# A change to a kernel

A Trainium2 kernel in raw Bass. Each change is traced through the code before it is run; then its result is given, and at the end why.

## The inputs

The reference program's inputs, by name, type and shape:

~~~text
x: float32 [2, 2048, 512]
condB_tauraws: float32 [2]
cond_256: float32 [2, 128]
condB_bn2: float32 [2]
cond_1024: float32 [2, 512]
itok_B_0_30: int32 [2]
itok_B_0_8: int32 [2]
itok_B_0_7: int32 [2]
L0_cond_tau_ctx: float32 []
L0_cond_Wg: float32 [512, 1024]
L0_cond_bg: float32 [512]
L0_cond_Wn1: float32 [128, 512]
L0_cond_bn1: float32 [128]
L0_cond_Wsoma: float32 [512, 512]
L0_cond_bsoma: float32 [512]
L0_cond_Wtemp: float32 [512, 512]
L0_cond_btemp: float32 [512]
L0_cond_Wout: float32 [512, 512]
L0_cond_gamma: float32 [512]
L0_cond_beta: float32 [512]
L1_cond_W: float32 [32, 512, 512]
L1_cond_b: float32 [32, 512]
L2_cond_W1: float32 [10, 512, 128]
L2_cond_b1: float32 [10, 128]
L2_cond_W2: float32 [10, 128, 512]
L2_cond_b2: float32 [10, 512]
L2_cond_gamma: float32 [10, 512]
L2_cond_beta: float32 [10, 512]
L3_cond_weight: float32 [8, 512, 512]
L3_cond_bias: float32 [8, 512]
~~~

## The kernel

This version passes the check below. Parts that the changes do not touch are left out, as marked.

~~~python
from contextlib import ExitStack
import concourse.bass as bass
from concourse import mybir
P = 128
BLK = 512
ALU = mybir.AluOpType
ACT = mybir.ActivationFunctionType
F32 = mybir.dt.float32
F32R = mybir.dt.float32r
I32 = mybir.dt.int32
EPS = 1e-5
def after(engine, semaphore, count):
    if not isinstance(count, int) or count > 0:
        engine.wait_ge(semaphore, count)
def residual_chain_kernel(nc: bass.Bass, t: dict, out: bass.AP):
    B, SEQ, E = t["x"].shape
    NC = E // P
    NBLK = B * SEQ // BLK
    PER_SEQ = SEQ // BLK
    TILES = BLK // P
    D = t["condB_tauraws"].shape[0]
    H = t["L0_cond_Wn1"].shape[0]
    A = t["L2_cond_W1"].shape[2]
    assert NC == 4 and TILES == 4 and D == 2 and B == 2 and H == P and A == P and NBLK == 8
# ... lines 25 to 30 stand in the diff
        def sem(name):
            return ctx.enter_context(nc.semaphore(name))
        wg_h, wg_l = sb("wg_h", [P, 2 * NC, E], F32R), sb("wg_l", [P, 2 * NC, E], F32R)
        ws_h, ws_l = sb("ws_h", [P, NC, E], F32R), sb("ws_l", [P, NC, E], F32R)
# ... lines 35 to 41 stand in the diff
        ctx_t = sb("ctx_t", [P, 2, BLK])
        c_h, c_l = sb("c_h", [P, NC, BLK], F32R), sb("c_l", [P, NC, BLK], F32R)
        h1 = sb("h1", [P, BLK])
        h_h, h_l = sb("h_h", [P, BLK], F32R), sb("h_l", [P, BLK], F32R)
        mod = sb("mod", [P, D, BLK])
        soma = sb("soma", [P, NC, BLK])
        gate = sb("gate", [P, 2, BLK])
        t_h, t_l = sb("t_h", [P, NC, BLK], F32R), sb("t_l", [P, NC, BLK], F32R)
        s_h, s_l = sb("s_h", [P, NC, BLK], F32R), sb("s_l", [P, NC, BLK], F32R)
        stage_a = sb("stage_a", [P, 4, E])
# ... lines 52 to 63 stand in the diff
        w_blend = sb("w_blend", [P, D, NC])
        taus = sb("taus", [P, 1 + D])
        alpha = sb("alpha", [P, 1 + D])
        carry = sb("carry", [P, 1 + D, NC])
# ... lines 68 to 74 left out
        l2names = ["b1", "lb1", "b2", "gamma2", "beta2", "b1b2", "beta_b2"]
        seq = {n: sb("seq_" + n, [P, B, NC]) for n in l2names}
        idx = sb("idx", [1, 8], I32)
        pt = [ctx.enter_context(nc.psum_tensor(f"pt{i}", [P, 512], F32)) for i in range(2)]
        pc = [ctx.enter_context(nc.psum_tensor(f"pc{i}", [P, 512], F32)) for i in range(2)]
# ... lines 80 to 91 stand in the diff
        w_turned = sem("w_turned")
        w_hi = sem("w_hi")
        w_lo = sem("w_lo")
        tx_done, h1_mm, soma_mm, mod_mm, z_mm, wt_mm, wo_mm = (
            sem(n) for n in ("tx_done", "h1_mm", "soma_mm", "mod_mm", "z_mm", "wt_mm", "wo_mm"))
        xcopy, ctx_hi, h1_gelu, h1_hi, soma_g, mod_t, z_t, weighed, temp_hi, gate_t, s_hi = (
            sem(n) for n in ("xcopy", "ctx_hi", "h1_gelu", "h1_hi", "soma_g", "mod_t", "z_t",
                             "weighed", "temp_hi", "gate_t", "s_hi"))
        xlo, ctx_scan, ctx_carry, ctx_lo, h1_lo, s_prod, s_lo, gated, prods, traces, tr_carry = (
            sem(n) for n in ("xlo", "ctx_scan", "ctx_carry", "ctx_lo", "h1_lo", "s_prod", "s_lo",
# ... lines 102 to 104 left out
        pool_step, ln_rstd = sem("pool_step"), sem("ln_rstd")
        y_in = [sem(f"y_in{s}") for s in range(2)]
        out_done = [sem(f"out_done{s}") for s in range(2)]
        (ty_done, l1_mm, tn_done, w1_mm, xx_mm, l3_mm) = (
            sem(n) for n in ("ty_done", "l1_mm", "tn_done", "w1_mm", "xx_mm", "l3_mm"))
        (y_hi, x2_hi, x2_all, relu_done, hid_hi, n2_act, n2_dve, x3_hi) = (
            sem(n) for n in ("y_hi", "x2_hi", "x2_all", "relu_done", "hid_hi", "n2_act", "n2_dve", "x3_hi"))
        (y_lo, x2_lo, hid_lo, ln2_stats, ln2_mv, x3_sum, x3_lo, out_ready) = (
            sem(n) for n in ("y_lo", "x2_lo", "hid_lo", "ln2_stats", "ln2_mv", "x3_sum", "x3_lo",
                             "out_ready"))
        ln2_rstd = sem("ln2_rstd")
# ... lines 116 to 123 stand in the diff
            if b == 0:
# ... lines 125 to 133 left out
        def l1_chunk(b, k):
            return l1_raw[b][k // 2][:, k % 2, :]
# ... lines 136 to 168 left out
        def _(sp):
            def load_weight(n):
                _, src, raw = L0W[n]
# ... lines 172 to 176 left out
            def load_x(i, j):
# ... lines 178 to 182 left out
                if isinstance(i, int) and i == NBLK:
                    sp.wait_ge(x1_out[j % 2], (j // 2 + 1) * 16)
                    src = tile_of(x1_tiles, 0, j)
                else:
                    src = tile_of(x_tiles, i, j)
                sp.dma_start(x_tok[:, j % 2, :], src).then_inc(x_in[j % 2], 16)
# ... lines 189 to 194 stand in the diff
            for j in range(TILES):
                load_x(0, j)
            load_weight(0)
            load_weight(1)
# ... lines 199 to 216 stand in the diff
                load_x(i + 1, 3)
                store_x1(j, 0)
# ... lines 219 to 234 stand in the diff
            which = [sp.value_load(idx[0:1, n:n + 1], min_val=0, max_val=m)
                     for n, m in enumerate([31, 31, 9, 9, 7, 7])]
            def cat(b):
                return which[b]
            def lang(b):
                return which[2 + b]
            def subj(b):
                return which[4 + b]
            def cols_of(src, n):
# ... lines 244 to 253 stand in the diff
            def load_l2(b):
                sp.dma_start(l2_raw[b][:, 0, :].rearrange("p (k a) -> p k a", k=NC),
                             t["L2_cond_W1"][bass.ds(lang(b), 1)].rearrange(
                                 "a (k p) h -> p (a k) h", p=P)).then_inc(l2_in[b], 16)
                sp.dma_start(l2_raw[b][:, 1, :], t["L2_cond_W2"][bass.ds(lang(b), 1)].rearrange(
                    "a p o -> (a p) o")).then_inc(l2_in[b], 16)
            def load_l3(b):
                sp.dma_start(l3_raw, t["L3_cond_weight"][bass.ds(subj(b), 1)].rearrange(
                    "a (k p) c -> p (a k) c", p=P)).then_inc(l3_in[b], 16)
# ... lines 263 to 269 stand in the diff
                else:
# ... lines 271 to 275 left out
            def first_weights():
                for done in (ctx_hi, ctx_lo, ctx_carry):
                    sp.wait_ge(done, NBLK * NC)
# ... lines 279 to 285 stand in the diff
            sp.wait_ge(s_prod, NBLK * NC)
            load_l2(0)
            for s in range(2):
# ... lines 289 to 296 stand in the diff
            load_again(NBLK - 1, 3)
            load_y(1, 2)
            load_y(1, 3)
            store_x1(NBLK - 1, 2)
# ... lines 301 to 315 stand in the diff
                sp.wait_ge(l3_turned, 2 * NC)
# ... lines 317 to 340 left out
        def _(pool):
            nc.gpsimd.memset(ident[:, :], 0.0).then_inc(pool_step, 1)
            pool.wait_ge(pool_step, 1)
            nc.gpsimd.affine_select(out=ident[:, :], in_=ident[:, :], compare_op=ALU.not_equal, fill=1.0,
# ... lines 345 to 354 stand in the diff
            for c, value in ((eps, EPS), (minus_half, -0.5), (minus_three, -3.0), (half, 0.5)):
                nc.gpsimd.memset(c, value).then_inc(pool_step, 1)
            pool.wait_ge(pool_step, 5)
            def inv_sqrt(tiles, at):
                n = tiles.stop - tiles.start
                v, y, q = newton[:, 0, 0:n], newton[:, 1, 0:n], newton[:, 2, 0:n]
                nc.gpsimd.tensor_tensor(v, mv[:, tiles, 1], eps[:, 0:n], ALU.add).then_inc(pool_step, 1)
# ... lines 362 to 364 left out
                nc.gpsimd.tensor_tensor(q, y, y, ALU.mult).then_inc(pool_step, 1)
# ... lines 366 to 373 left out
            def x_lo_part(i, k):
# ... lines 375 to 378 left out
                nc.gpsimd.tensor_tensor(x_l[:, :, tok], x_t[:, :, tok], x_h[:, :, tok].bitcast(F32),
                                        ALU.subtract).then_inc(xlo, 1)
            def norm_scale(j, k):
                pool.wait_ge(ln_mv, j * TILES + (k + 1))
# ... lines 383 to 391 stand in the diff
                x_lo_part(i + 1, 1)
                norm_scale(i - 1, 2)
# ... lines 394 to 399 stand in the diff
                    nc.gpsimd.tensor_tensor(chunk[:, o], chunk[:, o], ident[:, :], ALU.add).then_inc(eye, 1)
            def l1_residual(b):
                pool.wait_ge(l1_in[b], 32)
                add_eye([l1_chunk(b, q) for q in range(NC)], l1_eye)
            def l3_residual(b):
                pool.wait_ge(l3_in[b], 16)
                add_eye([l3_raw[:, q, :] for q in range(NC)], l3_eye)
            def linear_lo(b):
                wh, wl = l1_w(b)
                pool.wait_ge(l1_eye, (b + 1) * NC)
# ... lines 410 to 413 left out
            def adapter_lo(b):
                pool.wait_ge(l2_hi, b * 2 + 1)
                wh, wl = w1_w(b)
                nc.gpsimd.tensor_tensor(wl, l2_raw[b][:, 0, :].rearrange("p (k a) -> p k a", k=NC),
                                        wh.bitcast(F32), ALU.subtract).then_inc(l2_lo, 1)
                pool.wait_ge(l2_hi, b * 2 + 2)
                wh, wl = w2_w(b)
                nc.gpsimd.tensor_tensor(wl, l2_raw[b][:, 1, :], wh.bitcast(F32), ALU.subtract).then_inc(l2_lo, 1)
            second = 5 + NBLK * TILES * 6
            def norm2_scale(j):
                at = j * 8 + second
                pool.wait_ge(ln2_mv, j * TILES + TILES)
                nc.gpsimd.tensor_tensor(nbias[:, :], mv[:, :, 0], half, ALU.mult).then_inc(pool_step, 1)
                corr = inv_sqrt(slice(0, TILES), at + 1)
                nc.gpsimd.tensor_tensor(rstd[:, :], corr, minus_half, ALU.mult).then_inc(pool_step, 1)
# ... lines 429 to 434 stand in the diff
            linear_lo(0)
            norm_scale(NBLK - 2, 2)
# ... lines 437 to 446 stand in the diff
            l3_residual(1)
# ... lines 448 to 453 left out
        def _(pe):
            def product(acc, pairs, start=True, stop=True):
                n = len(pairs)
                for q, (ah, al, bh, bl) in enumerate(pairs):
                    nc.tensor.matmul(acc, ah, bh, start=start and q == 0, stop=False)
                    nc.tensor.matmul(acc, ah, bl, start=False, stop=False)
                    last = nc.tensor.matmul(acc, al, bh, start=False, stop=stop and q == n - 1)
                return last
            def turn(acc, sources, stop=True):
                for q, src in enumerate(sources):
                    last = nc.tensor.matmul(acc[:, q * P:(q + 1) * P], src, ident[:, :], is_transpose=True,
                                            start=(q == 0), stop=stop and (q == 3), skip_group_check=True)
                return last
            def out_cols(m):
                return slice(m * P, (m + 1) * P)
            def prepare(n, chunks):
                pe.wait_ge(weight_in[n], 16)
                raw = L0W[n][2]
                for k in chunks:
# ... lines 473 to 476 left out
                    pieces = ([raw[:, 0, out_cols(q)] for q in range(4)] if n == 0 else
                              [raw[:, q, out_cols(k)] for q in range(4)])
# ... lines 479 to 482 left out
            def turn_x(i, k):
                if isinstance(i, int) and i == 0:
# ... lines 485 to 492 stand in the diff
                turn(pt[k % 2], [src[:, out_cols(c)] for c in range(NC)]).then_inc(tx_done, 1)
            def h1_product(i):
                pe.wait_ge(xcopy, i * TILES + TILES)
                pe.wait_ge(xlo, i * TILES + TILES)
                product(pt[0][:, :], [(wn1_h[:, c, :], wn1_l[:, c, :], x_h[:, c, :], x_l[:, c, :])
                                      for c in range(NC)]).then_inc(h1_mm, 1)
            def soma_product(i, after_chunk=None):
                for m in range(NC):
                    if m >= 2:
                        pe.wait_ge(soma_g, i * NC + (m - 1))
                    else:
                        after(pe, z_t, i * NC + (m - 1))
                    o = out_cols(m)
                    product(pc[m % 2][:, :], [(ws_h[:, c, o], ws_l[:, c, o], x_h[:, c, :], x_l[:, c, :])
                                              for c in range(NC)]).then_inc(soma_mm, 1)
                    if after_chunk:
                        after_chunk(m)
# ... lines 510 to 517 stand in the diff
                        pe.wait_ge(soma_g, i * NC + (3 + m))
                    else:
                        pe.wait_ge(z_t, i * NC + (m - 1))
                    o = out_cols(m)
                    product(pc[m % 2][:, :],
# ... lines 523 to 534 left out
            def temp_product(j, halves=(0, 1)):
                def part(c, m):
# ... lines 537 to 541 left out
                    last = nc.tensor.matmul(pm[m][:, :], wt_l[:, c, o], t_h[:, c, :], start=False,
# ... lines 543 to 557 left out
            def out_product(j, k):
# ... lines 559 to 562 left out
                tok = out_cols(k)
                product(pm[k][:, :], [(s_h[:, c, tok], s_l[:, c, tok], wo_h[:, c, :], wo_l[:, c, :])
                                      for c in range(NC)]).then_inc(wo_mm, 1)
# ... lines 566 to 573 stand in the diff
                    turn_x(i + 1, k)
            pe.wait_ge(setup_done, 1)
# ... lines 576 to 579 left out
            ready(0)
# ... lines 581 to 587 stand in the diff
            turn_x(1, 0)
# ... lines 589 to 591 left out
            turn_x(1, 2)
# ... lines 593 to 602 stand in the diff
                out_product(0, k)
# ... lines 604 to 621 stand in the diff
                    pe.wait_ge(l3_hi, b * NC + k - 1)
                    pe.wait_ge(l3_lo, b * NC + k - 1)
                turn(bank, [l3_raw[:, q, out_cols(k)] for q in range(4)]).then_inc(l3_turned, 1)
            def turn_y(i, k, shared=False):
# ... lines 626 to 631 left out
                turn(pt[k % 2], [x_tok[:, k % 2, out_cols(c)] for c in range(NC)]).then_inc(ty_done, 1)
# ... lines 633 to 721 left out
            def last_step2(i, b):
# ... lines 723 to 736 left out
                for c in range(NC):
                    pe.wait_ge(x3_hi, i * NC + c + 1)
                    pe.wait_ge(x3_lo, i * NC + c + 1)
                    for k in range(TILES):
                        tok, bank = out_cols(k), l3_bank(i, k)
                        nc.tensor.matmul(bank[:, :], t_h[:, c, tok], wh[:, c, :], start=(c == 0), stop=False)
                        nc.tensor.matmul(bank[:, :], t_h[:, c, tok], wl[:, c, :], start=False, stop=False)
                        last = nc.tensor.matmul(bank[:, :], t_l[:, c, tok], wh[:, c, :], start=False,
# ... lines 745 to 756 stand in the diff
            out_product(NBLK - 1, 0)
            out_product(NBLK - 1, 1)
            turn_l3(0, 2, pt[0])
            turn_l3(0, 3, pt[1])
# ... lines 761 to 767 left out
            turn_y(1, 1)
# ... lines 769 to 779 stand in the diff
            with pe.Fori(2, PER_SEQ) as i:
                step2(i, 0, 0)
            pe.wait_ge(l1_hi, 2 * NC)
            pe.wait_ge(l1_lo, 2 * NC)
# ... lines 784 to 788 left out
        def _(act):
# ... lines 790 to 795 left out
            def copy_x(i, k):
# ... lines 797 to 801 left out
                src = pt[k % 2][:, :].rearrange("p (c q) -> p c q", c=NC)
                nc.scalar.activation(x_h[:, :, tok], src, ACT.Identity)
                nc.scalar.activation(x_t[:, :, tok], src, ACT.Identity).then_inc(xcopy, 1)
# ... lines 805 to 808 left out
                nc.scalar.activation(c_h[:, c, :], ctx_t[:, c % 2, :], ACT.Identity).then_inc(ctx_hi, 1)
# ... lines 810 to 818 stand in the diff
                after(act, s_lo, j * NC + (m - 1))
                nc.scalar.activation(gate[:, m % 2, :], pm[m][:, :], ACT.Tanh, bias=cols["btemp"][:, m:m + 1],
                                     scale=0.5).then_inc(gate_t, 1)
# ... lines 822 to 834 left out
            def soma_gelu(i, m):
                act.wait_ge(soma_mm, i * NC + (m + 1))
                after(act, s_prod, i * NC + (m - 3))
# ... lines 838 to 848 stand in the diff
                nc.scalar.activation(tr1[:, m % 2, :], pc[m % 2][:, :], ACT.Tanh, bias=cols["bg"][:, m:m + 1],
                                     scale=0.5).then_inc(z_t, 1)
            def weigh(i, m):
                act.wait_ge(traces, (i * NC + (m + 1)) * D)
                act.wait_ge(tr_carry, (i * NC + (m + 1)) * D)
                nc.scalar.activation(tr0[:, m % 2, :], tr0[:, m % 2, :], ACT.Identity,
                                     scale=w_blend[:, 0, m:m + 1]).then_inc(weighed, 1)
# ... lines 856 to 876 left out
            def step(i, first=False):
                gates(i - 1)
                hidden(i)
                soma_gelu(i, 0)
                context_hi(i, 0)
                soma_gelu(i, 1)
# ... lines 883 to 893 stand in the diff
                copy_x(0, k)
            prepare(0, [0])
            prepare(1, range(NC))
            act.wait_ge(consts_v, 1)
            nc.scalar.activation(alpha[:, :], taus[:, :], ACT.Tanh, scale=-0.5).then_inc(consts_a, 1)
            nc.scalar.activation(w_blend[:, :, :], dblend[:, :, :], ACT.Tanh, scale=0.5).then_inc(consts_a, 1)
# ... lines 900 to 939 left out
            def x2_parts(i, b, m):
# ... lines 941 to 945 left out
                nc.scalar.activation(x_t[:, m, :], pc[m % 2][:, :], ACT.Identity,
                                     bias=seq["b1b2"][:, b, m:m + 1]).then_inc(x2_hi, 1)
            def x2_beta(i, b, m):
                after(act, x3_sum, i * NC + (m - 3))
                act.wait_ge(x2_hi, i * NC + (m + 1))
                nc.scalar.activation(soma[:, m, :], x_t[:, m, :], ACT.Identity,
                                     bias=seq["beta_b2"][:, b, m:m + 1]).then_inc(x2_all, 1)
            def x3_hi_part(j, m):
                after(act, l3_mm, j * TILES)
                act.wait_ge(x3_sum, j * NC + (m + 1))
                nc.scalar.activation(t_h[:, m, :], gate[:, m % 2, :], ACT.Identity).then_inc(x3_hi, 1)
            def relu_part(i, b):
# ... lines 958 to 962 left out
                nc.scalar.activation(h_h[:, :], h1[:, :], ACT.Identity).then_inc(hid_hi, 1)
            def normalise(i, k):
                act.wait_ge(ln2_rstd, i + 1)
                after(act, tn_done, i * NC)
                nc.scalar.activation(stage_a[:, k, :], pm[k][:, :], ACT.Identity, bias=nbias[:, k:k + 1],
                                     scale=rstd[:, k:k + 1]).then_inc(n2_act, 1)
            def step2(i, b, nxt, weights=False, adapter=False):
# ... lines 970 to 972 left out
                x3_hi_part(i - 1, 0)
# ... lines 974 to 981 stand in the diff
                    copy_y(i + 1, 0)
# ... lines 983 to 1018 left out
            act.wait_ge(x1_out[1], 16 * 2 * NBLK)
# ... lines 1020 to 1026 stand in the diff
            with act.Fori(PER_SEQ + 1, NBLK - 1) as i:
                step2(i, 1, True)
            step2(NBLK - 1, 1, False)
            for m in range(NC):
                x3_hi_part(NBLK - 1, m)
        @block.vector
        def _(dve):
            def f32(ap):
                return ap.bitcast(F32)
# ... lines 1036 to 1048 left out
            def scan_context(i, c):
# ... lines 1050 to 1052 left out
                nc.vector.tensor_tensor_scan(ctx_t[:, c % 2, :], alpha[:, 0:1].to_broadcast([P, BLK]), x_t[:, c, :],
                                             carry[:, 0, c:c + 1], ALU.mult, ALU.add).then_inc(ctx_scan, 1)
            def carry_context(i, c):
                dve.wait_ge(ctx_scan, i * NC + (c + 1))
                nc.vector.tensor_scalar(carry[:, 0, c:c + 1], ctx_t[:, c % 2, BLK - 1:BLK],
                                        keep[:, bass.ds(i + 1, 1)], None, ALU.mult).then_inc(ctx_carry, 1)
            def split_context(i, c):
                dve.wait_ge(ctx_hi, i * NC + (c + 1))
                nc.vector.tensor_tensor(c_l[:, c, :], ctx_t[:, c % 2, :], f32(c_h[:, c, :]),
                                        ALU.subtract).then_inc(ctx_lo, 1)
            def context(i, hidden=True):
                dve.wait_ge(xcopy, i * TILES + TILES)
# ... lines 1065 to 1077 stand in the diff
                carry_context(i, 3)
# ... lines 1079 to 1085 stand in the diff
                dve.wait_ge(soma_g, j * NC + (m + 1))
                nc.vector.scalar_tensor_tensor(gate[:, m % 2, :], gate[:, m % 2, :], 1.0, soma[:, m, :],
                                               ALU.add, ALU.mult).then_inc(s_prod, 1)
            def gated_soma_lo(j, m):
                after(dve, wo_mm, j * TILES)
                dve.wait_ge(s_hi, j * NC + (m + 1))
                nc.vector.tensor_tensor(s_l[:, m, :], gate[:, m % 2, :], f32(s_h[:, m, :]),
                                        ALU.subtract).then_inc(s_lo, 1)
# ... lines 1094 to 1102 left out
            def gate_x(i, m):
                dve.wait_ge(z_t, i * NC + (m + 1))
                nc.vector.scalar_tensor_tensor(tr1[:, m % 2, :], tr1[:, m % 2, :], 1.0, x_t[:, m, :],
# ... lines 1106 to 1112 stand in the diff
                                               ALU.add, ALU.mult).then_inc(prods, 1)
            def scan_traces(i, m):
                after(dve, tr_carry, (i * NC + (m - 3)) * D)
                for d, tr in enumerate((tr0, tr1)):
                    dve.wait_ge(prods, i * (D * NC) + (m * D + d + 1))
                    nc.vector.tensor_tensor_scan(tr[:, m % 2, :], alpha[:, 1 + d:2 + d].to_broadcast([P, BLK]),
                                                 tr[:, m % 2, :], carry[:, 1 + d, m:m + 1], ALU.mult,
                                                 ALU.add).then_inc(traces, 1)
                for d, tr in enumerate((tr0, tr1)):
                    dve.wait_ge(traces, i * (D * NC) + (m * D + d + 1))
# ... lines 1123 to 1158 left out
            def norm_stats(j, k):
# ... lines 1160 to 1167 left out
                nc.vector.scalar_tensor_tensor(normed[:, k % 2, :], pm[k][:, :], mv[:, k, 0:1], gamma_row[:, :],
                                               ALU.subtract, ALU.mult).then_inc(ln_centred, 1)
# ... lines 1170 to 1176 stand in the diff
                j = i - 1
# ... lines 1178 to 1181 left out
                norm_sum(j, 0)
# ... lines 1183 to 1192 stand in the diff
                trace_part(i)
                tail(i)
            nc.vector.memset(keep[:, :], 1.0).then_inc(setup_v, 1)
            nc.vector.memset(carry[:, :, :], 0.0).then_inc(setup_v, 1)
            dve.wait_ge(setup_v, 2)
            for b in range(B + 1):
                nc.vector.memset(keep[:, b * PER_SEQ:b * PER_SEQ + 1], 0.0).then_inc(setup_v, 1)
            for k in range(TILES):
                x_lo_part(0, k)
# ... lines 1202 to 1227 stand in the diff
            prepare(2, [2, 3])
            prepare(3, range(NC))
            trace_part(0, first=True)
            blend_traces(0, 3)
            temporal_lo(0, 3)
# ... lines 1233 to 1246 stand in the diff
                wh, wl = l3_w(b)
                nc.vector.tensor_tensor(wl[:, k, :], bank[:, :], f32(wh[:, k, :]),
                                        ALU.subtract).then_inc(l3_lo, 1)
            def y_lo_part(i, k):
                tok = slice(k * P, (k + 1) * P)
                dve.wait_ge(y_hi, i * TILES + (k - 3))
                nc.vector.tensor_tensor(x_l[:, :, tok], pt[k % 2][:, :].rearrange("p (c q) -> p c q", c=NC),
                                        f32(x_h[:, :, tok]), ALU.subtract).then_inc(y_lo, 1)
            def x2_lo_part(i, b, m):
                after(dve, w1_mm, i)
                dve.wait_ge(x2_hi, i * NC + (m + 1))
                nc.vector.scalar_tensor_tensor(c_l[:, m, :], pc[m % 2][:, :], seq["b1"][:, b, m:m + 1],
                                               f32(c_h[:, m, :]), ALU.add, ALU.subtract).then_inc(x2_lo, 1)
# ... lines 1260 to 1286 left out
            def normalise(i, k):
                dve.wait_ge(ln2_rstd, i + 1)
                after(dve, tn_done, i * NC)
                nc.vector.tensor_scalar(stage_a[:, k, :], pm[k][:, :], rstd[:, k:k + 1], nbias[:, k:k + 1],
                                        ALU.mult, ALU.add).then_inc(n2_dve, 1)
            def step2(i, b, bp, weights=False):
                last = last_block(i)
                x2_lo_part(i, b, 0)
# ... lines 1295 to 1297 left out
                x3_lo_part(i - 1, 1)
# ... lines 1299 to 1307 stand in the diff
                    y_lo_part(i + 1, 1)
                output(i - 1, bp, 0)
                hid_lo_part(i)
                if not last:
# ... lines 1312 to 1330 left out
                if last:
# ... lines 1332 to 1339 stand in the diff
            subject_lo(0, 1, pt[1])
# ... lines 1341 to 1343 left out
            subject_lo(0, 2, pt[0])
            subject_lo(0, 3, pt[1])
# ... lines 1346 to 1349 left out
            x2_lo_part(0, 0, 2)
            x2_lo_part(0, 0, 3)
            y_lo_part(1, 0)
            y_lo_part(1, 1)
            norm_sum(NBLK - 1, 3)
# ... lines 1355 to 1369 stand in the diff
            step2(PER_SEQ, 1, 0)
# ... lines 1371 to 1406 left out
~~~

## The check

Each version is built for the chip and then run in the instruction-level simulator with its race detector on. The run must end, and the outputs must be finite and agree with the reference within bounds. A version can fail by a data race, a semaphore race, a deadlock, NaN or inf, wrong values, a read of memory that it has not written, or a refusal by the build. The simulator fills memory that was never written with NaN and refuses most reads of bytes that still belong to an earlier tile.

## Change 1, to the kernel above

~~~diff
--- before.py
+++ after.py
@@ -25,6 +25,7 @@
     x_tiles = t["x"].rearrange("b (n p) e -> (b n) p e", p=P)
     out_tiles = out.rearrange("b (n p) e -> (b n) p e", p=P)
     x1_tiles = nc.dram_tensor("x1_scratch", (NBLK * TILES, P, E), F32, kind="Internal").ap()
+    mod_rows = nc.dram_tensor("mod_scratch", (D, BLK), F32, kind="Internal").ap()
     with ExitStack() as ctx:
         def sb(name, shape, dt=F32):
             return ctx.enter_context(nc.sbuf_tensor(name, shape, dt))
@@ -35,7 +36,7 @@
         wt_h, wt_l = sb("wt_h", [P, NC, E], F32R), sb("wt_l", [P, NC, E], F32R)
         wo_h, wo_l = sb("wo_h", [P, NC, E], F32R), sb("wo_l", [P, NC, E], F32R)
         wn1_h, wn1_l = sb("wn1_h", [P, NC, H], F32R), sb("wn1_l", [P, NC, H], F32R)
-        wn2_h, wn2_l = sb("wn2_h", [P, D, P], F32R), sb("wn2_l", [P, D, P], F32R)
+        wn2_h, wn2_l = sb("wn2_h", [P, D], F32R), sb("wn2_l", [P, D], F32R)
         x_tok = sb("x_tok", [P, 2, E])
         x_h, x_l = sb("x_h", [P, NC, BLK], F32R), sb("x_l", [P, NC, BLK], F32R)
         x_t = sb("x_t", [P, NC, BLK])
@@ -52,12 +53,12 @@
         stage_b = sb("stage_b", [P, 4, E])
         x_again, normed = stage_a[:, 0:2, :], stage_a[:, 2:4, :]
         tr1, tr0 = stage_b[:, 0:2, :], stage_b[:, 2:4, :]
-        gamma_row = sb("gamma_row", [P, E])
+        gamma_row, beta_row = sb("gamma_row", [P, E]), sb("beta_row", [P, E])
         ident = sb("ident", [P, P])
-        names = ["bg", "bsoma", "btemp", "beta0"]
+        names = ["bg", "bsoma", "btemp"]
         cols = {n: sb("col_" + n, [P, NC]) for n in names}
         col_bn1 = sb("col_bn1", [P, 1])
-        col_bn2 = sb("col_bn2", [P, D])
+        col_bn2 = sb("col_bn2", [P, 1])
         col_wn2 = sb("col_wn2", [P, D])
         blend = sb("blend", [P, D, NC])
         dblend = sb("dblend", [P, D, NC])
@@ -80,12 +81,14 @@
         pm = [ctx.enter_context(nc.psum_tensor(f"pm{i}", [P, 512], F32)) for i in range(4)]
         x_in = [sem(f"x_in{s}") for s in range(2)]
         first_in = [sem(f"first_in{s}") for s in range(2)]
+        mod_out, mod_in = sem("mod_out"), sem("mod_in")
         again_in = [sem(f"again_in{s}") for s in range(2)]
         x1_out = [sem(f"x1_out{s}") for s in range(2)]
         small_in, wide_in = sem("small_in"), sem("wide_in")
         weight_in = [sem(f"weight_in{n}") for n in range(6)]
         idx_in = sem("idx_in")
-        l1_in, l2_in, l3_in, lw_in = ([sem(f"{n}{b}") for b in range(B)] for n in ("l1_in", "l2_in", "l3_in", "lw_in"))
+        l1_in, l2_in, l3_in = ([sem(f"{n}{b}") for b in range(B)] for n in ("l1_in", "l2_in", "l3_in"))
+        lw_in, b3_in = sem("lw_in"), sem("b3_in")
         setup_done = sem("setup_done")
         consts_v = sem("consts_v")
         consts_a = sem("consts_a")
@@ -116,8 +119,8 @@
         setup_v, stats_seen = sem("setup_v"), sem("stats_seen")
         l1_hi, l1_lo, l2_hi, l2_lo, l3_hi, l3_lo = (
             sem(n) for n in ("l1_hi", "l1_lo", "l2_hi", "l2_lo", "l3_hi", "l3_lo"))
-        l1_eye, l3_eye, l3_turned, bias_mm, bias_done = (
-            sem(n) for n in ("l1_eye", "l3_eye", "l3_turned", "bias_mm", "bias_done"))
+        l1_eye, l3_eye, l3_turned = (sem(n) for n in ("l1_eye", "l3_eye", "l3_turned"))
+        bias_done, beta_in = sem("bias_done"), sem("beta_in")
         def l1_w(b):
             return wg_h[:, b * NC:(b + 1) * NC, :], wg_l[:, b * NC:(b + 1) * NC, :]
         def w1_w(b):
@@ -189,6 +192,12 @@
             def load_again(j, k):
                 after(sp, x1_out[k % 2], (j * 2 + k // 2) * 16)
                 sp.dma_start(x_again[:, k % 2, :], tile_of(x_tiles, j, k)).then_inc(again_in[k % 2], 16)
+            def spread_mod(i):
+                sp.wait_ge(mod_t, i + 1)
+                after(sp, prods, i * (D * NC))
+                sp.dma_start(mod_rows, h1[0:D, :]).then_inc(mod_out, 16)
+                sp.wait_ge(mod_out, i * 16 + 16)
+                sp.dma_start(mod[:, :, :], mod_rows.partition_broadcast(P)).then_inc(mod_in, 16)
             def store_x1(j, k):
                 sp.wait_ge(x1_ready, j * TILES + k + 1)
                 sp.dma_start(tile_of(x1_tiles, j, k), x_again[:, k % 2, :]).then_inc(x1_out[k % 2], 16)
@@ -199,18 +208,22 @@
             with nc.allow_non_contiguous_dma(reason="bias columns, a few hundred words"):
                 sp.dma_start(col_bn1[:, :], t["L0_cond_bn1"].rearrange("(p k) -> p k", k=1)).then_inc(small_in, 16)
                 for n, src in (("bsoma", "L0_cond_bsoma"), ("bg", "L0_cond_bg"),
-                               ("btemp", "L0_cond_btemp"), ("beta0", "L0_cond_beta")):
+                               ("btemp", "L0_cond_btemp")):
                     sp.dma_start(cols[n][:, :], t[src].rearrange("(k p) -> p k", p=P)).then_inc(small_in, 16)
                 for d in range(D):
                     sp.dma_start(blend[:, d, :], t["cond_1024"][d, :].rearrange("(k p) -> p k", p=P)).then_inc(small_in, 16)
             load_weight(2)
             load_weight(3)
-            def step(i, weights=None):
+            def step(i, first=False, weights=None):
                 j = i - 1
+                if not first:
+                    store_x1(j - 1, 2)
+                    store_x1(j - 1, 3)
                 load_x(i + 1, 0)
                 load_x(i + 1, 1)
                 load_again(j, 0)
                 load_again(j, 1)
+                spread_mod(i)
                 if weights:
                     weights()
                 load_x(i + 1, 2)
@@ -219,16 +232,15 @@
                 store_x1(j, 1)
                 load_again(j, 2)
                 load_again(j, 3)
-                store_x1(j, 2)
-                store_x1(j, 3)
             load_x(1, 0)
             load_x(1, 1)
             load_weight(4)
+            spread_mod(0)
             load_x(1, 2)
             load_x(1, 3)
             load_weight(5)
             sp.wait_ge(w_turned, W_BEFORE[5] + W_COUNT[5])
-            step(1)
+            step(1, first=True)
             with sp.Fori(2, NBLK - 1) as i:
                 step(i)
             sp.wait_ge(idx_in, 48)
@@ -244,10 +256,10 @@
                 return src[bass.ds(n, 1), :].rearrange("a (k p) -> p (a k)", p=P)
             with nc.allow_non_contiguous_dma(reason="bias columns, a few hundred words"):
                 for b in range(B):
-                    sp.dma_start(seq["b1"][:, b, :], cols_of(t["L1_cond_b"], cat(b))).then_inc(lw_in[b], 16)
-                    sp.dma_start(seq["lb1"][:, b, 0:1], cols_of(t["L2_cond_b1"], lang(b))).then_inc(lw_in[b], 16)
+                    sp.dma_start(seq["b1"][:, b, :], cols_of(t["L1_cond_b"], cat(b))).then_inc(lw_in, 16)
+                    sp.dma_start(seq["lb1"][:, b, 0:1], cols_of(t["L2_cond_b1"], lang(b))).then_inc(lw_in, 16)
                     for n, src in (("b2", "L2_cond_b2"), ("gamma2", "L2_cond_gamma"), ("beta2", "L2_cond_beta")):
-                        sp.dma_start(seq[n][:, b, :], cols_of(t[src], lang(b))).then_inc(lw_in[b], 16)
+                        sp.dma_start(seq[n][:, b, :], cols_of(t[src], lang(b))).then_inc(lw_in, 16)
             def load_l1(b, half):
                 src = t["L1_cond_W"][bass.ds(cat(b), 1)].rearrange("a (k p) o -> p (a k) o", p=P)
                 sp.dma_start(l1_raw[b][half], src[:, 2 * half:2 * half + 2, :]).then_inc(l1_in[b], 16)
@@ -263,7 +275,7 @@
             def load_b3(b):
                 sp.wait_ge(prods, NBLK * NC * D)
                 sp.dma_start(mod[:, b, :], t["L3_cond_bias"][bass.ds(subj(b), 1), :].rearrange(
-                    "a c -> (a c)").partition_broadcast(P)).then_inc(lw_in[b], 16)
+                    "a c -> (a c)").partition_broadcast(P)).then_inc(b3_in, 16)
             def load_y(i, j):
                 if isinstance(i, int) and i == 1 and j < 2:
                     sp.wait_ge(tx_done, NBLK * TILES + TILES)
@@ -279,7 +291,7 @@
                 load_l1(0, 0)
                 sp.wait_ge(prods, NBLK * NC * D)
                 load_l1(0, 1)
-            step(NBLK - 1, first_weights)
+            step(NBLK - 1, weights=first_weights)
             sp.wait_ge(temp_lo, NBLK * NC)
             sp.wait_ge(temp_hi, NBLK * NC)
             load_l3(0)
@@ -289,8 +301,13 @@
                 sp.wait_ge(x1_out[s], 16 * 2 * 2)
             load_y(1, 0)
             load_y(1, 1)
+            store_x1(NBLK - 2, 2)
+            store_x1(NBLK - 2, 3)
             load_again(NBLK - 1, 0)
             load_again(NBLK - 1, 1)
+            sp.wait_ge(l3_turned, NC)
+            load_l1(1, 0)
+            load_l1(1, 1)
             store_x1(NBLK - 1, 0)
             store_x1(NBLK - 1, 1)
             load_again(NBLK - 1, 2)
@@ -301,15 +318,12 @@
             store_x1(NBLK - 1, 3)
             for s in range(2):
                 sp.wait_ge(x1_out[s], 16 * 2 * NBLK)
-            sp.wait_ge(l3_turned, NC)
-            load_l1(1, 0)
-            load_l1(1, 1)
-            for done, count in ((l1_hi, NC), (l1_lo, NC), (bias_mm, 1)):
+            for done, count in ((l1_hi, NC), (l1_lo, NC)):
                 sp.wait_ge(done, count)
             load_b3(0)
             load_b3(1)
             def second_l3():
-                for done, count in ((l1_hi, 2 * NC), (l1_lo, 2 * NC), (bias_mm, 2)):
+                for done, count in ((l1_hi, 2 * NC), (l1_lo, 2 * NC)):
                     sp.wait_ge(done, count)
                 load_l3(1)
             def second_l2():
@@ -345,10 +359,11 @@
                                     base=0, pattern=[[-1, P]], channel_multiplier=1).then_inc(setup_done, 1)
             with nc.allow_non_contiguous_dma(reason="bias columns, a few hundred words"):
                 pool.dma_start(col_wn2[:, :], t["cond_256"].rearrange("d p -> p d")).then_inc(wide_in, 16)
-                pool.dma_start(col_bn2[:, :], t["condB_bn2"].partition_broadcast(P)).then_inc(wide_in, 16)
+                pool.dma_start(col_bn2[0:D, :], t["condB_bn2"].rearrange("(d k) -> d k", k=1)).then_inc(wide_in, 16)
                 pool.dma_start(taus[:, 0:1], t["L0_cond_tau_ctx"].partition_broadcast(P)).then_inc(wide_in, 16)
                 pool.dma_start(taus[:, 1:1 + D], t["condB_tauraws"].partition_broadcast(P)).then_inc(wide_in, 16)
                 pool.dma_start(gamma_row[:, :], t["L0_cond_gamma"].partition_broadcast(P)).then_inc(wide_in, 16)
+                pool.dma_start(beta_row[:, :], t["L0_cond_beta"].partition_broadcast(P)).then_inc(wide_in, 16)
             for n, src in enumerate(("itok_B_0_30", "itok_B_0_8", "itok_B_0_7")):
                 pool.dma_start(idx[0:1, 2 * n:2 * n + 2], t[src].rearrange("(a k) -> a k", a=1)).then_inc(idx_in, 16)
             eps, minus_half, minus_three, half = (const[:, q, :] for q in range(4))
@@ -383,9 +398,16 @@
                 corr = inv_sqrt(slice(k, k + 1), j * (TILES * 6) + (5 + k * 6))
                 nc.gpsimd.tensor_tensor(rstd[:, k:k + 1], corr, minus_half[:, 0:1], ALU.mult).then_inc(ln_rstd, 1)
                 pool.wait_ge(ln_rstd, j * TILES + (k + 1))
+            def add_beta(j, k):
+                pool.wait_ge(again_in[k % 2], (j * 2 + (k // 2 + 1)) * 16)
+                nc.gpsimd.tensor_tensor(x_again[:, k % 2, :], x_again[:, k % 2, :], beta_row[:, :],
+                                        ALU.add).then_inc(beta_in, 1)
             for k in range(TILES):
                 x_lo_part(1, k)
+            pool.wait_ge(wide_in, 16 * 6)
             with pool.Fori(1, NBLK - 1) as i:
+                add_beta(i - 1, 0)
+                add_beta(i - 1, 1)
                 norm_scale(i - 1, 0)
                 x_lo_part(i + 1, 0)
                 norm_scale(i - 1, 1)
@@ -394,6 +416,8 @@
                 norm_scale(i - 1, 3)
                 x_lo_part(i + 1, 2)
                 x_lo_part(i + 1, 3)
+                add_beta(i - 1, 2)
+                add_beta(i - 1, 3)
             def add_eye(chunks, eye):
                 for q, chunk in enumerate(chunks):
                     o = slice(q * P, (q + 1) * P)
@@ -429,6 +453,8 @@
                 nc.gpsimd.tensor_tensor(nbias[:, :], corr, nbias[:, :], ALU.mult).then_inc(ln2_rstd, 1)
                 pool.wait_ge(pool_step, at + 8)
                 pool.wait_ge(ln2_rstd, j + 1)
+            add_beta(NBLK - 2, 0)
+            add_beta(NBLK - 2, 1)
             l1_residual(0)
             norm_scale(NBLK - 2, 0)
             norm_scale(NBLK - 2, 1)
@@ -437,10 +463,18 @@
             norm_scale(NBLK - 2, 3)
             x_lo_part(NBLK, 0)
             x_lo_part(NBLK, 1)
+            add_beta(NBLK - 2, 2)
+            add_beta(NBLK - 2, 3)
             l3_residual(0)
             adapter_lo(0)
-            for k in range(TILES):
-                norm_scale(NBLK - 1, k)
+            add_beta(NBLK - 1, 0)
+            add_beta(NBLK - 1, 1)
+            norm_scale(NBLK - 1, 0)
+            norm_scale(NBLK - 1, 1)
+            add_beta(NBLK - 1, 2)
+            norm_scale(NBLK - 1, 2)
+            add_beta(NBLK - 1, 3)
+            norm_scale(NBLK - 1, 3)
             l1_residual(1)
             norm2_scale(0)
             linear_lo(1)
@@ -485,8 +519,8 @@
                     pe.wait_ge(x_in[k] if k < 2 else first_in[k - 2], 16)
                 else:
                     pe.wait_ge(x_in[k % 2], (i * 2 + k // 2) * 16)
-                if k < 2:
-                    after(pe, mod_t, i * D + (k + 1 - D))
+                if k == 0:
+                    after(pe, mod_t, i)
                 if k >= 2:
                     pe.wait_ge(xcopy, i * TILES + (k - 1))
                 src = x_first(k) if isinstance(i, int) and i == 0 else x_tok[:, k % 2, :]
@@ -510,8 +544,7 @@
             def mod_product(i):
                 pe.wait_ge(h1_hi, i + 1)
                 pe.wait_ge(h1_lo, i + 1)
-                for d in range(D):
-                    product(pt[d][:, :], [(wn2_h[:, d, :], wn2_l[:, d, :], h_h[:, :], h_l[:, :])]).then_inc(mod_mm, 1)
+                product(pt[0][0:D, :], [(wn2_h[:, :], wn2_l[:, :], h_h[:, :], h_l[:, :])]).then_inc(mod_mm, 1)
             def z_product(i, first=False):
                 for m in range(NC):
                     if m < 2:
@@ -566,8 +599,7 @@
             def step(i):
                 temp_product(i - 1)
                 h1_product(i)
-                soma_product(i)
-                mod_product(i)
+                soma_product(i, lambda m: mod_product(i) if m == 2 else None)
                 z_product(i)
                 for k in range(TILES):
                     out_product(i - 1, k)
@@ -581,7 +613,7 @@
             h1_product(0)
             ready(1)
             soma_product(0, lambda m: prepare(2 + m // 2, [m % 2 * 2, m % 2 * 2 + 1]))
-            pe.wait_ge(consts_v, 1 + D)
+            pe.wait_ge(consts_v, 2)
             mod_product(0)
             ready(2)
             z_product(0, first=True)
@@ -593,10 +625,9 @@
             turn_x(1, 3)
             temp_product(0, [1])
             h1_product(1)
-            soma_product(1)
+            soma_product(1, lambda m: mod_product(1) if m == 2 else None)
             pe.wait_ge(gate_t, NC)
             prepare(5, range(NC))
-            mod_product(1)
             z_product(1)
             ready(5)
             for k in range(TILES):
@@ -604,18 +635,6 @@
                 turn_x(2, k)
             with pe.Fori(2, NBLK) as i:
                 step(i)
-            def beta_product(b):
-                pe.wait_ge(l1_eye, (b + 1) * NC)
-                if b == 0:
-                    pe.wait_ge(z_t, NBLK * NC)
-                else:
-                    pe.wait_ge(x2_hi, NC)
-                    pe.wait_ge(x2_lo, NC)
-                for m in range(NC):
-                    for c in range(NC):
-                        last = nc.tensor.matmul(pc[1][:, 2 * m:2 * m + 1], l1_chunk(b, c)[:, out_cols(m)],
-                                                cols["beta0"][:, c:c + 1], start=(c == 0), stop=(c == NC - 1))
-                last.then_inc(bias_mm, 1)
             def turn_l3(b, k, bank):
                 pe.wait_ge(l3_eye, (b + 1) * NC)
                 if k >= 2:
@@ -745,12 +764,10 @@
                                                 stop=(c == NC - 1))
                         if c == NC - 1:
                             last.then_inc(l3_mm, 1)
-            beta_product(0)
             temp_product(NBLK - 1)
             pe.wait_ge(l1_hi, NC)
             pe.wait_ge(l1_lo, NC)
             l1_product(0, 0, 0)
-            pe.wait_ge(bias_done, 1)
             l1_product(0, 0, 1)
             turn_l3(0, 0, pt[0])
             turn_l3(0, 1, pt[1])
@@ -769,11 +786,9 @@
             w1_product(0, 0)
             turn_y(1, 2)
             turn_y(1, 3)
-            beta_product(1)
             pe.wait_ge(ln_centred, NBLK * TILES)
             for k in range(TILES):
                 xx_product(0, 0, k)
-            pe.wait_ge(bias_done, 2)
             step2(1, 0, 0, weights=True)
             pe.wait_ge(l3_hi, 2 * NC)
             pe.wait_ge(l3_lo, 2 * NC)
@@ -810,9 +825,10 @@
             def hidden(i):
                 act.wait_ge(h1_mm, i + 1)
                 after(act, h1_lo, i)
+                after(act, mod_out, i * 16)
                 nc.scalar.activation(h1[:, :], pt[0][:, :], ACT.Gelu, bias=col_bn1[:, 0:1]).then_inc(h1_gelu, 1)
                 act.wait_ge(h1_gelu, i + 1)
-                after(act, mod_mm, i * D)
+                after(act, mod_mm, i)
                 nc.scalar.activation(h_h[:, :], h1[:, :], ACT.Identity).then_inc(h1_hi, 1)
             def gate_tanh(j, m):
                 act.wait_ge(wt_mm, j * NC + (m + 1))
@@ -838,11 +854,9 @@
                 nc.scalar.activation(soma[:, m, :], pc[m % 2][:, :], ACT.Gelu,
                                      bias=cols["bsoma"][:, m:m + 1]).then_inc(soma_g, 1)
             def mod_tanh(i):
-                for d in range(D):
-                    act.wait_ge(mod_mm, i * D + (d + 1))
-                    after(act, prods, i * (D * NC))
-                    nc.scalar.activation(mod[:, d, :], pt[d][:, :], ACT.Tanh, bias=col_bn2[:, d:d + 1],
-                                         scale=0.5).then_inc(mod_t, 1)
+                act.wait_ge(mod_mm, i + 1)
+                nc.scalar.activation(h1[0:D, :], pt[0][0:D, :], ACT.Tanh, bias=col_bn2[0:D, 0:1],
+                                     scale=0.5).then_inc(mod_t, 1)
             def z_tanh(i, m):
                 act.wait_ge(z_mm, i * NC + (m + 1))
                 after(act, temp_lo, i * NC + (m - 1))
@@ -883,11 +897,11 @@
                 context_hi(i, 1)
                 context_hi(i, 2)
                 soma_gelu(i, 2)
+                mod_tanh(i)
                 context_hi(i, 3)
                 soma_gelu(i, 3)
                 if first:
                     prepare(5, range(NC))
-                mod_tanh(i)
                 trace_part(i)
                 trace_end(i)
             for k in range(TILES):
@@ -974,8 +988,8 @@
                 x3_hi_part(i - 1, 1)
                 x2_parts(i, b, 1)
                 x3_hi_part(i - 1, 2)
+                x3_hi_part(i - 1, 3)
                 x2_parts(i, b, 2)
-                x3_hi_part(i - 1, 3)
                 x2_beta(i, b, 0)
                 x2_parts(i, b, 3)
                 if nxt:
@@ -1020,7 +1034,6 @@
             normalise(0, 0)
             normalise(0, 1)
             step2(1, 0, True, weights=True)
-            act.wait_ge(bias_done, 2)
             with act.Fori(2, PER_SEQ) as i:
                 step2(i, 0, True)
             step2(PER_SEQ, 1, True, adapter=True)
@@ -1065,13 +1078,13 @@
                 after(dve, z_mm, i * NC)
                 scan_context(i, 0)
                 scan_context(i, 1)
+                if hidden:
+                    hidden_lo(i)
                 carry_context(i, 0)
                 split_context(i, 0)
                 scan_context(i, 2)
                 carry_context(i, 1)
                 split_context(i, 1)
-                if hidden:
-                    hidden_lo(i)
                 scan_context(i, 3)
                 carry_context(i, 2)
                 split_context(i, 2)
@@ -1079,7 +1092,7 @@
                 split_context(i, 3)
             def hidden_lo(i):
                 dve.wait_ge(h1_hi, i + 1)
-                after(dve, mod_mm, i * D)
+                after(dve, mod_mm, i)
                 nc.vector.tensor_tensor(h_l[:, :], h1[:, :], f32(h_h[:, :]), ALU.subtract).then_inc(h1_lo, 1)
             def gate_soma(j, m):
                 dve.wait_ge(gate_t, j * NC + (m + 1))
@@ -1106,7 +1119,7 @@
                                                ALU.add, ALU.mult).then_inc(gated, 1)
             def modulate(i, m):
                 dve.wait_ge(gated, i * NC + (m + 1))
-                dve.wait_ge(mod_t, i * D + D)
+                dve.wait_ge(mod_in, i * 16 + 16)
                 nc.vector.scalar_tensor_tensor(tr0[:, m % 2, :], mod[:, 0, :], 2.0, tr1[:, m % 2, :],
                                                ALU.add, ALU.mult).then_inc(prods, 1)
                 nc.vector.scalar_tensor_tensor(tr1[:, m % 2, :], mod[:, 1, :], 2.0, tr1[:, m % 2, :],
@@ -1170,7 +1183,7 @@
             def norm_sum(j, k):
                 dve.wait_ge(ln_centred, j * TILES + (k + 1))
                 dve.wait_ge(ln_rstd, j * TILES + (k + 1))
-                dve.wait_ge(again_in[k % 2], (j * 2 + (k // 2 + 1)) * 16)
+                dve.wait_ge(beta_in, j * TILES + (k + 1))
                 nc.vector.scalar_tensor_tensor(x_again[:, k % 2, :], normed[:, k % 2, :], rstd[:, k:k + 1],
                                                x_again[:, k % 2, :], ALU.mult, ALU.add).then_inc(x1_ready, 1)
             def tail(i):
@@ -1183,10 +1196,13 @@
                 norm_stats(j, 2)
                 norm_sum(j, 1)
                 norm_stats(j, 3)
+            def norm_end(j):
                 norm_sum(j, 2)
                 norm_sum(j, 3)
             def step(i, first=False):
                 gates(i - 1)
+                if not first:
+                    norm_end(i - 2)
                 context(i)
                 if first:
                     prepare(5, range(NC))
@@ -1202,26 +1218,21 @@
             prepare(0, [0])
             prepare(1, range(NC))
             dve.wait_ge(small_in, 16 * 7)
-            dve.wait_ge(wide_in, 16 * 5)
+            dve.wait_ge(wide_in, 16 * 6)
             for d in range(D):
                 nc.vector.tensor_tensor(dblend[:, d, :], blend[:, d, :], blend[:, 1 - d, :],
                                         ALU.subtract).then_inc(setup_v, 1)
             nc.vector.tensor_scalar(cols["bg"][:, :], cols["bg"][:, :], 0.5, None, ALU.mult).then_inc(setup_v, 1)
             nc.vector.tensor_scalar(cols["btemp"][:, :], cols["btemp"][:, :], 0.5, None, ALU.mult).then_inc(setup_v, 1)
-            nc.vector.tensor_scalar(col_bn2[:, :], col_bn2[:, :], 0.5, None, ALU.mult).then_inc(consts_v, 1)
+            nc.vector.tensor_scalar(col_bn2[0:D, :], col_bn2[0:D, :], 0.5, None, ALU.mult).then_inc(consts_v, 1)
             dve.wait_ge(consts_a, 2)
             nc.vector.tensor_scalar(alpha[:, :], alpha[:, :], 0.5, 0.5, ALU.mult, ALU.add).then_inc(setup_v, 1)
             nc.vector.tensor_scalar(w_blend[:, :, :], w_blend[:, :, :], 0.125, 0.125, ALU.mult,
                                     ALU.add).then_inc(setup_v, 1)
             dve.wait_ge(setup_v, 7 + B + D)
-            dve.wait_ge(setup_done, 1)
-            for d in range(D):
-                nc.vector.tensor_scalar(wn2_h[:, d, :], ident[:, :], 0.0, col_wn2[:, d:d + 1], ALU.mult,
-                                        ALU.add).then_inc(setup_v, 1)
-            dve.wait_ge(setup_v, 7 + B + 2 * D)
-            for d in range(D):
-                nc.vector.tensor_scalar(wn2_l[:, d, :], f32(wn2_h[:, d, :]), -1.0, col_wn2[:, d:d + 1], ALU.mult,
-                                        ALU.add).then_inc(consts_v, 1)
+            nc.vector.tensor_scalar(wn2_h[:, :], col_wn2[:, :], 1.0, None, ALU.mult).then_inc(setup_v, 1)
+            dve.wait_ge(setup_v, 8 + B + D)
+            nc.vector.tensor_tensor(wn2_l[:, :], col_wn2[:, :], f32(wn2_h[:, :]), ALU.subtract).then_inc(consts_v, 1)
             hidden_lo(0)
             prepare(2, [0, 1])
             context(0, hidden=False)
@@ -1233,14 +1244,10 @@
             step(1, first=True)
             with dve.Fori(2, NBLK) as i:
                 step(i)
-            def biases(b):
-                dve.wait_ge(bias_mm, b + 1)
-                dve.wait_ge(lw_in[b], 16 * 5)
-                share = pc[1][:, 0:2 * NC].rearrange("p (c q) -> p c q", q=2)[:, :, 0]
-                nc.vector.tensor_tensor(seq["b1"][:, b, :], share, seq["b1"][:, b, :], ALU.add).then_inc(setup_v, 1)
-                dve.wait_ge(setup_v, 7 + B + 2 * D + b + 1)
-                nc.vector.tensor_tensor(seq["b1b2"][:, b, :], seq["b1"][:, b, :], seq["b2"][:, b, :], ALU.add)
-                nc.vector.tensor_tensor(seq["beta_b2"][:, b, :], seq["beta2"][:, b, :], seq["b2"][:, b, :],
+            def biases():
+                dve.wait_ge(lw_in, 16 * 5 * B)
+                nc.vector.tensor_tensor(seq["b1b2"][:, :, :], seq["b1"][:, :, :], seq["b2"][:, :, :], ALU.add)
+                nc.vector.tensor_tensor(seq["beta_b2"][:, :, :], seq["beta2"][:, :, :], seq["b2"][:, :, :],
                                         ALU.subtract).then_inc(bias_done, 1)
             def subject_lo(b, k, bank):
                 dve.wait_ge(l3_hi, b * NC + k + 1)
@@ -1299,9 +1306,9 @@
                 x2_lo_part(i, b, 1)
                 x3_sum_part(i - 1, bp, 2)
                 x3_sum_part(i - 1, bp, 3)
-                x2_lo_part(i, b, 2)
                 x3_lo_part(i - 1, 2)
                 x3_lo_part(i - 1, 3)
+                x2_lo_part(i, b, 2)
                 x2_lo_part(i, b, 3)
                 if not last:
                     y_lo_part(i + 1, 0)
@@ -1332,8 +1339,9 @@
                     output(i - 1, bp, 3)
             x_lo_part(NBLK, 2)
             x_lo_part(NBLK, 3)
-            biases(0)
+            biases()
             gates(NBLK - 1)
+            norm_end(NBLK - 2)
             x2_lo_part(0, 0, 0)
             x2_lo_part(0, 0, 1)
             subject_lo(0, 0, pt[0])
@@ -1355,15 +1363,13 @@
             hid_lo_part(0)
             y_lo_part(1, 2)
             y_lo_part(1, 3)
-            biases(1)
             for k in range(TILES):
                 norm2_stats(0, k)
             for s in range(2):
                 dve.wait_ge(x1_out[s], 16 * 2 * NBLK)
             normalise(0, 2)
             normalise(0, 3)
-            dve.wait_ge(lw_in[0], 16 * 6)
-            dve.wait_ge(lw_in[1], 16 * 6)
+            dve.wait_ge(b3_in, 16 * B)
             step2(1, 0, 0, weights=True)
             with dve.Fori(2, PER_SEQ) as i:
                 step2(i, 0, 0)
~~~

### Trace

1. The hunks in order.
 - DRAM: `mod_scratch` (D, 512) added.
 - SBUF: `wn2_h/l` become [P, D]; `beta_row` is added; `beta0` leaves `names`; `col_bn2` becomes [P, 1].
 - Semaphores: `mod_out`, `mod_in`, `b3_in`, `beta_in` added; `lw_in` becomes a single one; `bias_mm` removed.
 - SP: `spread_mod` added; `beta0` load dropped; stores of tiles 2 and 3 deferred by one step; `lw_in`/`b3_in` loads; epilogue reordered, `load_l1(1, *)` earlier.
 - Pool: `col_bn2[0:D]` and `beta_row` loads; `add_beta` calls.
 - PE: one `mod_product` into `pt[0][0:D, :]`, moved after soma chunk 2; `beta_product` gone; `turn_x` waits changed.
 - ACT: `hidden` waits on `mod_out`; `mod_tanh` writes `h1[0:D]`; x3/x2 parts reordered.
 - DVE: `hidden_lo` earlier; `modulate` waits on `mod_in`; `norm_sum` waits on `beta_in`; `norm_end` deferred; setup constants reduced; one `biases()`.

2. `mod_rows` and `mod`. `spread_mod(i)` waits `mod_t` for i+1 and `prods` for i*8, sends `h1[0:D, :]` to DRAM, waits `mod_out` for i*16+16, then broadcasts. The Trainium skill's DMA page says a DMA reading what an earlier one wrote needs the first one's full completion count. That wait is present. Is the previous broadcast still reading `mod_rows` at block i? The 8i `prods` come after `dve.wait_ge(mod_in, i * 16 + 16)` of block i-1, so both DMAs of i-1 have landed. Shapes: the [2, 512] source broadcasts to [128, 2, 512], matching `mod`. Closed.

3. `h1` shared by the hidden layer and the tanh result. `mod_tanh(i)` waits `mod_mm` for i+1; PE issued that product after `h1_hi` and `h1_lo` for i+1, so `hidden_lo` has read `h1`. The next `hidden(i+1)` waits `after(act, mod_out, i * 16)` with its own index, covering the DMA read. Closed by those two lines.

4. `pt[0]` and `pt[1]`. The small product writes partitions 0 and 1 of `pt[0]`. `hidden(i)` read the bank before `h1_hi`, which PE waits for. `turn_x(i+1, 0)` waits `mod_t` for i+1. `pt[1]` is no longer used by the modulation, and its previous copy is covered by `h1_product`'s wait for `xcopy` i*4+4. Stationary [128, 2], moving [128, 512], output [2, 512] float32 is one bank, and all start at partition 0. Closed.

5. Does the moved `mod_product` block itself? PE issues soma chunk 2, then waits for `h1_hi` and `h1_lo`. DVE runs `hidden_lo` after scans 0 and 1, and ACT runs `hidden(i)` before the Gelus. ACT `mod_tanh` stands after `soma_gelu(i, 2)`, whose product was issued before. No cycle.

6. Steady stores, middle trip i=4, j=3. SP first does `store_x1(2, 2)` and `(2, 3)`, needing `x1_ready` 11 and 12. DVE supplies these by `norm_end(2)` in step 4, after `gates(3)`. That needs `beta_in` 11 and 12, from Pool trip 3, which needs `load_again(2, 2)` and `(2, 3)` from SP step 3. `load_again(3, 0)` then waits `x1_out[0]` for 96, the six slot-0 stores of blocks 0 to 2. First trip: step(1) stores no earlier tile, and DVE skips `norm_end`. Last: `norm_end(NBLK - 2)` follows `gates(NBLK - 1)`, and SP stores (6, 2), (6, 3) after waiting for `s_prod` 32. Counts agree.

7. `add_beta`. `x_again` is loaded, Pool waits for the slot's `again_in` count, adds in place, and DVE waits `beta_in` for j*4+k+1. Pool increments run 0, 1, 2, 3 in every block, the epilogue included. `pool_step` is untouched, so `inv_sqrt` counts hold. `beta_row` is written by the sixth `wide_in` DMA, and Pool waits `16 * 6`: wn2, bn2, two taus, gamma, beta make six. Both operands are SBUF. Closed.

8. Epilogue. SP now waits `l3_turned` for 4 before `store_x1(7, 0)`. Could turning L3 depend on that store? `turn_l3` needs `l3_eye`, from `l3_residual(0)`, whose load came earlier; the second pair needs `l3_hi` and `l3_lo`. `load_again(7, 0)` and `(7, 1)` are issued before the wait, so any first `norm_sum` in the omitted lines could still proceed. Pool reaches `add_beta(7, 2)` only after `norm_scale(7, 1)`, so stores 7,0 and 7,1 can clear. Where `l1_raw[1]` lies is left out; no verdict is drawn from it.

9. Bias loads. `lw_in` receives 5 DMAs per b, 10 in all, 160; `biases()` waits `16 * 5 * B` = 160. `b3_in` gets 2, 32, and the wait is 32. Both are full totals, so partial completions of several DMAs in flight cannot satisfy them. Setup counter: 2 + 3 keep entries, 2 dblend, 2 halvings, 2 alpha/blend = 11 = 7+B+D; then wn2_h makes 12 = 8+B+D. `consts_v` gets col_bn2 and wn2_l, 2, and PE waits 2. Closed.

10. SBUF space. Savings are 2 × 1016 bytes from wn2, 16 from beta0 and 4 from `col_bn2`, against 2048 for `beta_row`. Growth is nil to a few dozen bytes with padding.

11. `small_in`, the same bookkeeping. Its increments on SP: `col_bn1` once; the loop over bias columns, formerly ("bsoma", "bg", "btemp", "beta0"), now three; `blend` for d = 0 and 1. Before: 1 + 4 + 2 = 7 DMAs, 112. After: 1 + 3 + 2 = 6 DMAs, 96. The DVE line stands unchanged in the last setup hunk: `dve.wait_ge(small_in, 16 * 7)`, that is 112. Is there another increment? The old seven equal the old constant exactly, and the diff adds none. An unseen eighth would have made the old wait one that a subset of DMAs in flight could meet. So the value stops at 96.

12. Consequence. DVE stands at that line for ever, before `consts_v` and `hidden_lo(0)`. ACT is stopped at `act.wait_ge(consts_v, 1)`. PE can get no further than `pe.wait_ge(consts_v, 2)`, before `mod_product(0)`, so `mod_t` never rises. SP can get no further than `sp.wait_ge(mod_t, i + 1)` in `spread_mod(0)`. Nothing frees DVE.

13. Weighing. The new DRAM round trip, the reuse of `h1` and the deferred stores all close on their semaphores. The removed `beta0` load took one increment of 16 with it while its wait kept seven. That fault sits in setup, on every schedule, and precedes almost all of the new accesses. The forecast is a hang.

Verdict before the run: it deadlocks (chance of passing: 3 in 100).

### Result

The version deadlocked.

~~~text
DeadlockException: Deadlock detected!
simulate(): machine quiescent with 41 timeline(s) still parked — deadlock:
  core 0 I-1185: parked on SemWait { wait: SyncWait { sync_type: semaphore, id: 144, ant_name: Some("soma_g"), wait_mode: sem_ge_imm, wait_value: Some(1), wait_reg: None }, receive_overhead_ns: 29 }
  core 0 I-3583: parked on SemWait { wait: SyncWait { sync_type: semaphore, id: 128, ant_name: Some("consts_v"), wait_mode: sem_ge_imm, wait_value: Some(1), wait_reg: None }, receive_overhead_ns: 8 }
~~~

## Trying a fix

Step 11 found it. The printed part of the message, two of 41 parked timelines, shows the consequence in step 12: ACT waits for `consts_v` 1, so `soma_g` 1 never comes. The unchanged `small_in` wait must ask for six DMAs, 96.

~~~diff
--- before.py
+++ after.py
@@ -1218,5 +1218,5 @@
             prepare(0, [0])
             prepare(1, range(NC))
-            dve.wait_ge(small_in, 16 * 7)
+            dve.wait_ge(small_in, 16 * 6)
             dve.wait_ge(wide_in, 16 * 6)
             for d in range(D):
~~~

Six `small_in` DMAs give 96, the full total, so DVE goes on and every loaded column has landed. `consts_v` then reaches 1 and 2, which frees ACT and PE. The risk is a second fault behind setup: the `mod_rows` round trip, the deferred stores, or the early `load_l1(1, 0)` whose destination is left out. The printed counts for these close, so a pass is likely. Chance of passing: 86 in 100.

The patched version passed the check.

The run confirms that six increments satisfy `small_in` and that nothing behind setup fails in the simulator; the patched version was not run on a chip. The patch cures the fault and gives up nothing: all six DMAs are still awaited and the whole change stays. That ACT's first `soma_gelu` lies behind its `consts_v` wait rests partly on left-out lines, though the message fits. No printed line shows another place to mend.

## Why change 1 failed

The rule is arithmetic in the code: a `wait_ge` above the total of all increments never passes. Before the change, seven loads matched `16 * 7`; that equality alone protected the line. A chip would hang too, since the Trainium skill's page on debugging hangs lists unsatisfiable semaphore waits as a cause of hangs (not run).

The trace in hindsight. The forecast of the trace was right, and by the real cause; step 11 decided it.

The parked wait for `soma_g` 1 fits PE standing inside `soma_product(0, ...)` at m = 2, at `pe.wait_ge(soma_g, i * NC + (m - 1))`, within the bound that step 12 gives for PE, though the message names no engine. Whether SP stops in `spread_mod(0)` or before it is not shown by the message, and the waits in `load_x` and `load_weight` that come before it are left out.

Step 8 left the place of `l1_raw[1]` open. The patched version keeps that order of loads and meets no fault in the check.

To carry over. When a change drops or adds an instruction that increments a semaphore, such as a DMA on a shared load semaphore, recount every increment of that semaphore and compare the total with each wait on it, including waits on other engines that the diff leaves untouched.
